# Bias-selection columns broadcast inside the matmul, and the expert-weight norm work rescheduled across the FFN front and routing

A Trainium2 kernel in raw Bass, reviewed for correctness before it was run.

## The reference

~~~python
import numpy as np
import jax
import jax.numpy as jnp
def _softmax(x, axis=-1):
    return jax.nn.softmax(x, axis=axis)
def _gelu(x):
    return jax.nn.gelu(x, approximate=True)
def _silu(x):
    return jax.nn.silu(x)
def _sigmoid(x):
    return jax.nn.sigmoid(x)
def _layernorm(x, axis=-1, eps=1e-05):
    m = jnp.mean(x, axis=axis, keepdims=True)
    v = jnp.var(x, axis=axis, keepdims=True)
    return (x - m) / jnp.sqrt(v + eps)
def _scatter_add(tgt, idx, src, axis=0):
    return tgt.at[idx].add(src)
def _segment_sum(src, seg, n):
    return jax.ops.segment_sum(src, seg, n)
kernel_name = 'mk_macaron_d1_jaxref_r8_9bcf20'
def setup_inputs(seed: int=0):
    np.random.seed(seed)
    _w = jnp.asarray
    def _L0_attn_setup():
        import jax, jax.numpy as jnp
        import numpy as np
        B, S, D = (4, 512, 256)
        IDENTITY_WEIGHT = 0.5
        ROT_DIM = D // 2
        def _layernorm(x, gamma, beta, eps=1e-05):
            mu = jnp.mean(x, axis=-1, keepdims=True)
            var = jnp.var(x, axis=-1, keepdims=True)
            return (x - mu) * jax.lax.rsqrt(var + eps) * gamma + beta
        def _rotary(t, rot_dim, theta=10000.0):
            seq = t.shape[-2]
            inv_freq = 1.0 / theta ** (jnp.arange(0, rot_dim, 2, dtype=jnp.float32) / rot_dim)
            freqs = jnp.arange(seq, dtype=jnp.float32)[:, None] * inv_freq[None, :]
            freqs = jnp.repeat(freqs, 2, axis=-1)
            cos, sin = (jnp.cos(freqs), jnp.sin(freqs))
            t_rot, t_pass = (t[..., :rot_dim], t[..., rot_dim:])
            x1, x2 = (t_rot[..., 0::2], t_rot[..., 1::2])
            rot_half = jnp.stack([-x2, x1], axis=-1).reshape(t_rot.shape)
            return jnp.concatenate([t_rot * cos + rot_half * sin, t_pass], axis=-1)
        def _cos_sim(x):
            return x / jnp.linalg.norm(x, axis=-1, keepdims=True)
        key = jax.random.key(seed)
        ks = jax.random.split(key, 3)
        scale = 0.02
        return {'X': jax.random.normal(ks[0], (B, S, D), jnp.float32), 'W_in': jax.random.normal(ks[1], (D, 3 * D), jnp.float32) * scale, 'b_in': jnp.zeros((3 * D,), jnp.float32), 'W_out': jax.random.normal(ks[2], (D, D), jnp.float32) * scale, 'b_out': jnp.zeros((D,), jnp.float32), 'gamma': jnp.ones((D,), jnp.float32), 'beta': jnp.zeros((D,), jnp.float32)}
    _L0_attn_in = _L0_attn_setup()
    def _L0_ffn_setup():
        import jax, jax.numpy as jnp
        import numpy as np
        ALPHA = 1.702
        LIMIT = 7.0
        TOP_K = 4
        B, S, H = (1, 128, 256)
        E, D = (16, 256)
        key = jax.random.key(seed)
        ks = jax.random.split(key, 7)
        s = 0.02
        return {'hidden_states': jax.random.normal(ks[0], (B, S, H), dtype=jnp.float32), 'router_weight': jax.random.normal(ks[1], (E, H), dtype=jnp.float32) * s, 'router_bias': jax.random.normal(ks[2], (E,), dtype=jnp.float32) * s, 'gate_up_proj': jax.random.normal(ks[3], (E, H, 2 * D), dtype=jnp.float32) * s, 'gate_up_proj_bias': jax.random.normal(ks[4], (E, 2 * D), dtype=jnp.float32) * s, 'down_proj': jax.random.normal(ks[5], (E, D, H), dtype=jnp.float32) * s, 'down_proj_bias': jax.random.normal(ks[6], (E, H), dtype=jnp.float32) * s}
    _L0_ffn_in = _L0_ffn_setup()
    _d = {'L0_attn_X': _L0_attn_in['X'], 'L0_attn_W_in': _L0_attn_in['W_in'], 'L0_attn_b_in': _L0_attn_in['b_in'], 'L0_attn_W_out': _L0_attn_in['W_out'], 'L0_attn_b_out': _L0_attn_in['b_out'], 'L0_attn_gamma': _L0_attn_in['gamma'], 'L0_attn_beta': _L0_attn_in['beta'], 'L0_ffn_router_weight': _L0_ffn_in['router_weight'], 'L0_ffn_router_bias': _L0_ffn_in['router_bias'], 'L0_ffn_gate_up_proj': _L0_ffn_in['gate_up_proj'], 'L0_ffn_gate_up_proj_bias': _L0_ffn_in['gate_up_proj_bias'], 'L0_ffn_down_proj': _L0_ffn_in['down_proj'], 'L0_ffn_down_proj_bias': _L0_ffn_in['down_proj_bias']}
    _x0 = _d['L0_attn_X']
    _d['L0_attn_X'] = jax.random.normal(jax.random.fold_in(jax.random.key(seed), 1), (8, 256, 256), dtype=_x0.dtype)
    del _x0
    return _d
def reference(L0_attn_X, L0_attn_W_in, L0_attn_b_in, L0_attn_W_out, L0_attn_b_out, L0_attn_gamma, L0_attn_beta, L0_ffn_router_weight, L0_ffn_router_bias, L0_ffn_gate_up_proj, L0_ffn_gate_up_proj_bias, L0_ffn_down_proj, L0_ffn_down_proj_bias):
    def _L0_attn_ref(X, W_in, b_in, W_out, b_out, gamma, beta):
        import jax, jax.numpy as jnp
        import numpy as np
        B, S, D = (4, 512, 256)
        IDENTITY_WEIGHT = 0.5
        ROT_DIM = D // 2
        def _layernorm(x, gamma, beta, eps=1e-05):
            mu = jnp.mean(x, axis=-1, keepdims=True)
            var = jnp.var(x, axis=-1, keepdims=True)
            return (x - mu) * jax.lax.rsqrt(var + eps) * gamma + beta
        def _rotary(t, rot_dim, theta=10000.0):
            seq = t.shape[-2]
            inv_freq = 1.0 / theta ** (jnp.arange(0, rot_dim, 2, dtype=jnp.float32) / rot_dim)
            freqs = jnp.arange(seq, dtype=jnp.float32)[:, None] * inv_freq[None, :]
            freqs = jnp.repeat(freqs, 2, axis=-1)
            cos, sin = (jnp.cos(freqs), jnp.sin(freqs))
            t_rot, t_pass = (t[..., :rot_dim], t[..., rot_dim:])
            x1, x2 = (t_rot[..., 0::2], t_rot[..., 1::2])
            rot_half = jnp.stack([-x2, x1], axis=-1).reshape(t_rot.shape)
            return jnp.concatenate([t_rot * cos + rot_half * sin, t_pass], axis=-1)
        def _cos_sim(x):
            return x / jnp.linalg.norm(x, axis=-1, keepdims=True)
        Xn = _layernorm(X, gamma, beta)
        QKV = Xn @ W_in + b_in
        Q, K, V = jnp.split(QKV, 3, axis=-1)
        K = _rotary(K, ROT_DIM)
        V = _rotary(V, ROT_DIM)
        A = jnp.sum(_cos_sim(K) * _cos_sim(V), axis=-2)
        A = (1.0 - IDENTITY_WEIGHT) * A + IDENTITY_WEIGHT
        Y = A[:, None, :] * Q
        Y = Y @ W_out + b_out
        return Y + X
    def _L0_ffn_ref(hidden_states, router_weight, router_bias, gate_up_proj, gate_up_proj_bias, down_proj, down_proj_bias):
        import jax, jax.numpy as jnp
        import numpy as np
        ALPHA = 1.702
        LIMIT = 7.0
        TOP_K = 4
        B, S, H = (1, 128, 256)
        E, D = (16, 256)
        batch, seq, hdim = hidden_states.shape
        x = hidden_states.reshape(-1, hdim)
        T = x.shape[0]
        logits = x @ router_weight.T + router_bias
        top_val, top_idx = jax.lax.top_k(logits, TOP_K)
        top_val = jax.nn.softmax(top_val, axis=-1)
        router_scores = jnp.zeros_like(logits).at[jnp.arange(T)[:, None], top_idx].set(top_val)
        gate_up = jnp.einsum('th,ehd->etd', x, gate_up_proj) + gate_up_proj_bias[:, None, :]
        gate = gate_up[..., ::2]
        up = gate_up[..., 1::2]
        gate = jnp.minimum(gate, LIMIT)
        up = jnp.clip(up, -LIMIT, LIMIT)
        glu = gate * jax.nn.sigmoid(gate * ALPHA)
        out = jnp.einsum('etd,edh->eth', (up + 1.0) * glu, down_proj) + down_proj_bias[:, None, :]
        out = out * router_scores.T[:, :, None]
        out = out.sum(axis=0)
        return out.reshape(batch, seq, hdim)
    x = L0_attn_X
    x = x + 0.5 * _L0_ffn_ref(_layernorm(x, axis=-1), L0_ffn_router_weight, L0_ffn_router_bias, L0_ffn_gate_up_proj, L0_ffn_gate_up_proj_bias, L0_ffn_down_proj, L0_ffn_down_proj_bias)
    x = x + _L0_attn_ref(_layernorm(x, axis=-1), L0_attn_W_in, L0_attn_b_in, L0_attn_W_out, L0_attn_b_out, L0_attn_gamma, L0_attn_beta)
    x = x + 0.5 * _L0_ffn_ref(_layernorm(x, axis=-1), L0_ffn_router_weight, L0_ffn_router_bias, L0_ffn_gate_up_proj, L0_ffn_gate_up_proj_bias, L0_ffn_down_proj, L0_ffn_down_proj_bias)
    return x
_drawn_inputs = setup_inputs
def setup_inputs(seed=0):
    import zlib
    import numpy as np
    out = dict(_drawn_inputs(seed))
    spreads = {'L0_attn_b_in': (0.0, 0.8),
     'L0_attn_b_out': (0.0, 0.1),
     'L0_attn_gamma': (1.0, 0.6),
     'L0_attn_beta': (0.0, 2.0)}
    factors = {'L0_ffn_router_weight': 2.804,
     'L0_ffn_router_bias': 26.545,
     'L0_ffn_gate_up_proj_bias': 33.988,
     'L0_ffn_down_proj_bias': 7.484}
    for name, (base, spread) in spreads.items():
        noise = np.random.default_rng([zlib.crc32(name.encode()), seed]).standard_normal(out[name].shape)
        drawn = base * np.exp(spread * noise) if base else spread * noise
        out[name] = jnp.asarray(drawn.astype(out[name].dtype))
    for name, factor in factors.items():
        out[name] = (out[name] * factor).astype(out[name].dtype)
    return out
~~~

## The kernel before

This version passed the check below.

Parts that the change does not touch are left out, as marked.

~~~python
from contextlib import ExitStack
import numpy as np
import concourse.bass as bass
from concourse import mybir
ALU = mybir.AluOpType
ACT = mybir.ActivationFunctionType
F32 = mybir.dt.float32
F16 = mybir.dt.float16
BF16 = mybir.dt.bfloat16
I32 = mybir.dt.int32
U32 = mybir.dt.uint32
AX_X = mybir.AxisListType.X
P = 128
BATCH, SEQ, D = 8, 256, 256
TOKENS = BATCH * SEQ
NT = TOKENS // P
GT = 4
NG = NT // GT
C = D // P
EXPERTS, TOP_K = 16, 4
HID = 256
GU = 2 * HID
UNROLL = 4
YL = 4
LATE = 2
TILES = TOKENS * TOP_K // P + EXPERTS - 1
LONG = 2 * UNROLL
TILES = -(-TILES // LONG) * LONG
ROT = D // 2
HALF = ROT // 2
LIMIT, ALPHA = 7.0, 1.702
EPS = 1e-5
BW = GU + D
BROWS = 3 * (EXPERTS + 1)
BCOL = (EXPERTS + 1) * BW // P
WE = C * GU + C * D
WB = EXPERTS // NG
GRAMS = WB * WE // P
GRAMS_AT = 4
SUMS_AT = GRAMS_AT + GRAMS // 2
BEFORE_STORES = (3, 5, 8, 10)
POOL_E = WB - 1
STEP_E = 2
H_SCALE = 256.0
XBUF = 3
CONST = {}
# ... lines 47 to 49 left out
CONST_W = sum(w for _, w in CONST.values())
PW = {"rw": (0, C * EXPERTS), "gamma": (C * EXPERTS, C), "beta": (C * EXPERTS + C, C), "bq": (C * EXPERTS + 2 * C, C)}
PW_W = C * EXPERTS + 3 * C
T_LIM, T_NLIM, T_S, T_ALPHA, T_HID, T_Y, T_W = range(7)
def macaron_kernel(nc, x, consts, consts16, rbias, pweights, w_in, w_out, w_exp, bias, out):
    x_v = x.rearrange("(i p) d -> p i d", p=P)
    out_v = out.rearrange("(i p) d -> p i d", p=P)
    xn_dram = nc.dram_tensor("xn_dram", [TOKENS, 2 * D], F16, kind="Internal").ap()
    y_dram = nc.dram_tensor("y_dram", [TOP_K * TOKENS + TILES * P, D], F32, kind="Internal").ap()
    y_v = y_dram[0:TOP_K * TOKENS, :].rearrange("(k i p) d -> p k i d", k=TOP_K, p=P)
    bias_dram = [nc.dram_tensor(f"bias_dram{w}", [3, (EXPERTS + 1) * w], BF16, kind="Internal").ap()
                 for w in (GU, D)]
    xn_v = xn_dram.rearrange("(i p) d -> p i d", p=P)
    with ExitStack() as ctx:
        def sb(name, shape, dt=F32):
            return ctx.enter_context(nc.sbuf_tensor(name, shape, dt))
        def sem(name):
            return ctx.enter_context(nc.semaphore(name))
        bank = [ctx.enter_context(nc.psum_tensor(f"bank{n}", [P, 512], F32)) for n in range(8)]
        wexp = sb("wexp", [P, EXPERTS, WE])
        w16 = wexp[:, :, :].bitcast(F16)
        biases = sb("biases", [P, BW], BF16)
        pick = sb("pick", [P, EXPERTS + 2, P], BF16)
        bkv, bout = biases[:, 0:2 * D], biases[:, 2 * D:BW]
        X = sb("X", [P, NT, D])
        xnT = sb("xnT", [P, 2, C, GT * P])
        win = sb("win", [P, C, 3 * D])
        wout = sb("wout", [P, C, D])
        cst = sb("cst", [P, CONST_W])
        rb = sb("rb", [P, EXPERTS])
        pw = sb("pw", [P, PW_W])
        xn = sb("xn", [P, XBUF, GT, D])
        xs = sb("xs", [P, 2, GT, 2 * D], F16)
        onesb = sb("onesb", [P, P], BF16)
        cst16 = sb("cst16", [P, 3 * P], F16)
        lowm, iota16, ident16 = cst16[:, 0:P], cst16[:, P:2 * P], cst16[:, 2 * P:3 * P]
        wdiag = sb("wdiag", [P, WB, P])
        wsq = sb("wsq", [P, EXPERTS])
        wtot = sb("wtot", [P, EXPERTS])
        wint = sb("wint", [P, 3, EXPERTS], I32)
        wscale = sb("wscale", [P, EXPERTS])
        winv = sb("winv", [P, EXPERTS])
        pickcol = sb("pickcol", [P, EXPERTS + 2])
        table = sb("table", [P, EXPERTS, T_W])
        cols = sb("cols", [P, 4, T_W])
        epsc = sb("epsc", [P, 1])
        stats = sb("stats", [P, 3, GT, 6])
        mv = sb("mv", [P, 3, GT, 2])
        rstd = sb("rstd", [P, 3, GT])
        tops = sb("tops", [P, NT, 8])
        wk = sb("wk", [P, NT, TOP_K])
        gidx = sb("gidx", [P, TILES], U32)
# ... lines 102 to 105 left out
        WORK = 24 * 256
        work = sb("work", [P, WORK])
        def wk_area(at, *shape):
            n = int(np.prod(shape))
            names = "abc"[:len(shape)]
# ... lines 111 to 152 left out
        RING = 8
# ... lines 154 to 170 left out
        BIAS_AT = WORK - 9 * BCOL // 2
# ... lines 172 to 174 left out
        bpart = wk_area(BIAS_AT + 3 * BCOL, 3 * BCOL // 2).bitcast(BF16).rearrange("p (n j) -> p n j", n=3)
        def const(name):
            at, w = CONST[name]
            return cst[:, at:at + w]
# ... lines 179 to 187 left out
        def pwt(name):
            at, w = PW[name]
            return pw[:, at:at + w]
        rw = pwt("rw").rearrange("p (c e) -> p c e", c=C)
        const_in, pw_in, attw_in = map(
            sem, ("const_in", "pw_in", "attw_in"))
        w_loaded = [sem(f"w_loaded{b}") for b in range(NG)]
        table_set, bias_split, bias_stored, bias_rows, ones_set = map(
            sem, ("table_set", "bias_split", "bias_stored", "bias_rows", "ones_set"))
        w_grams, w_diag, w_sums, w_scales, w_hi, w_scaled, w_lo, w_lo_dve, picks_set = map(
            sem, ("w_grams", "w_diag", "w_sums", "w_scales", "w_hi", "w_scaled", "w_lo", "w_lo_dve", "picks_set"))
        x_in = [sem(f"x_in{g}") for g in range(NG)]
        dve_step = sem("dve_step")
        out_stored = sem("out_stored")
        def signals(tag, names, **lists):
            one = {n: sem(f"{tag}_{n}") for n in names.split()}
            one.update({n: [sem(f"{tag}_{n}{m}") for m in range(count)] for n, count in lists.items()})
            return one
        FFN = ("var std xn xn_ps xnT logit_ps logit wexp_in wexp pre cnt_ps hot slot_hot tile_hot place_ps cols gcol scol ecol etile_ps "
               "etile gidx sidx xhi xlo xt_ps xt tcols gu_ps gate up prod sig hid ht_ps hid_hi hid_lo y_ps y")
# ... lines 208 to 213 left out
        def _(sp):
# ... lines 215 to 221 left out
            for e in range(EXPERTS):
                sp.dma_start(raw_places[e], w_exp[:, e, :]).then_inc(w_loaded[e // WB], 16)
                if e in BEFORE_STORES:
                    g = BEFORE_STORES.index(e)
                    sp.wait_ge(ffn[0]["xn_stored"][g % 2], 16 * (g // 2 + 1))
            sp.wait_ge(w_hi, EXPERTS)
            sp.wait_ge(w_lo_dve, NG)
            sp.dma_start(win[:, :, :], w_in).then_inc(attw_in, 16)
            sp.dma_start(wout[:, :, :], w_out).then_inc(attw_in, 16)
# ... lines 231 to 241 left out
            sp.wait_ge(out_stored, 16 * NT)
        @block.gpsimd
        def _(pool):
            nc.gpsimd.memset(onesb[:, :], 1.0).then_inc(ones_set, 1)
            nc.gpsimd.memset(epsc[:, :], EPS).then_inc(ones_set, 1)
            nc.gpsimd.memset(ones32, 1.0).then_inc(ones_set, 1)
            nc.gpsimd.memset(biases[:, :], 0.0).then_inc(ones_set, 1)
            def split_lo(s, g, xb):
                pool.wait_ge(s["xhi"], g + 1)
                nc.gpsimd.tensor_tensor(xs[:, g % 2, :, D:2 * D], xn[:, xb], xs[:, g % 2, :, 0:D],
                                        ALU.subtract).then_inc(s["xlo"], 1)
            def weights_lo(g):
                for e in range(g * WB, g * WB + POOL_E):
                    pool.wait_ge(w_scaled, g * POOL_E + e % WB + 1)
                    nc.gpsimd.tensor_tensor(w16[:, e, WE:2 * WE], raw_places[e], w16[:, e, 0:WE],
                                            ALU.subtract).then_inc(w_lo, 1)
            def make_picks():
                pool.wait_ge(table_set, 1)
                nc.gpsimd.tensor_copy(pick[:, :, :], pickcol[:, :].unsqueeze(2)
                                      .to_broadcast([P, EXPERTS + 2, P])).then_inc(picks_set, 1)
            def tile_hots(s):
                pool.wait_ge(const_in, 32)
                pool.wait_ge(s["hot"], 1)
                for n in range(2, TOP_K * NT, 3):
                    if n >= RING:
                        pool.wait_ge(s["place_ps"], n - RING + 1)
                    nc.gpsimd.tensor_scalar(tile_hot[:, n % RING, :], iota16[:, 0:TILES], jf[:, n:n + 1],
                                            const("tid1")[:, n % NT:n % NT + 1], ALU.is_equal,
                                            ALU.mult).then_inc(s["tile_hot_pool"], 1)
            def tile(s, j, u, lo):
                if lo + UNROLL < TILES:
                    pool.wait_ge(s["xt_ps"], j + 1)
                    gather(s, j + UNROLL, u)
                if lo >= LATE:
                    scatter(s, j - LATE, (u - LATE) % UNROLL, lo - LATE)
            def copy_cols(s, dst, src, signal, count):
                nc.gpsimd.tensor_copy(dst, src).then_inc(signal, 1)
                pool.wait_ge(signal, count)
                pool.sem_inc(s["cols"], 1)
            def gather(s, j, u):
                copy_cols(s, gcol[:, u:u + 1], gidx[:, bass.ds(j, 1)], s["gcol"], j + 1)
                nc.gpsimd.indirect_dma_start(
                    out=xg[:, u, :], out_offset=None, in_=xn_dram,
                    in_offset=bass.IndirectOffsetOnAxis(ap=gcol[:, u:u + 1], axis=0)).then_inc(s["gathered"][u], 16)
            def scatter(s, j, u, lo):
                if lo >= UNROLL:
                    pool.wait_ge(s["scattered"][u], 4 * j - 4 * u)
                pool.wait_ge(s["y"], j + 1)
                copy_cols(s, scol[:, u:u + 1], sidx[:, bass.ds(j, 1)], s["scol"], j + 1)
                nc.gpsimd.indirect_dma_start(
                    out=y_dram, out_offset=bass.IndirectOffsetOnAxis(ap=scol[:, u:u + 1], axis=0),
                    in_=yb[:, u, :], in_offset=None).then_inc(s["scattered"][u], 16)
            def bias_parts_to_rows():
                pool.wait_ge(bias_split, 1)
                sides = ((0, GU), (GU, D))
                for dram, (at, w) in zip(bias_dram, sides):
                    nc.gpsimd.dma_start(dram.rearrange("n (p j) -> p n j", p=P),
                                        bpart[:, :, BCOL * at // BW:BCOL * (at + w) // BW]).then_inc(bias_stored, 16)
                pool.wait_ge(bias_stored, 32)
                pool.wait_ge(ones_set, 4)
                for dram, (at, w) in zip(bias_dram, sides):
                    nc.gpsimd.dma_start(biases[0:BROWS, at:at + w],
                                        dram.rearrange("n (e w) -> (n e) w", w=w)).then_inc(bias_rows, 16)
            def attention(s, front):
                for g in range(NG + 1):
                    for t in range(GT):
# ... lines 308 to 310 left out
                        half = t % 2
                        pool.wait_ge(s["kv"], n + 1)
                        if n >= 2:
                            pool.wait_ge(s["kvprod"], n - 1)
                        k_and_v = kv[:, t, :].rearrange("p (m d) -> p m d", m=2)
                        sin = const("sin")[:, half * ROT:(half + 1) * ROT].unsqueeze(1).to_broadcast([P, 2, ROT])
                        nc.gpsimd.tensor_tensor(rots[:, n % 2, :].rearrange("p (m d) -> p m d", m=2),
                                                k_and_v[:, :, 0:ROT], sin, ALU.mult).then_inc(s["rots"], 1)
                        if t == 0 and g >= 2:
                            pool.wait_ge(s["a_ps"], g - 1)
                        nc.gpsimd.tensor_tensor(kvprod[:, t, ROT:D], k_and_v[:, 0, ROT:D], k_and_v[:, 1, ROT:D],
                                                ALU.mult).then_inc(s["kvpass"], 1)
                    if g < NG:
                        pool.wait_ge(s["xin"], g + 1)
                        for t in range(GT):
                            n = g * GT + t
# ... lines 327 to 330 left out
            for f in range(2):
                s = ffn[f]
                if f == 1:
                    attention(att, s)
                    tile_hots(s)
                else:
                    split_lo(s, 0, 0)
                    bias_parts_to_rows()
                    for g in range(1, NG):
                        split_lo(s, g, g % XBUF)
                    for g in range(NG):
                        weights_lo(g)
                    make_picks()
                pool.wait_ge(s["gidx"], 1)
                pool.wait_ge(s["sidx"], 1)
                for b in range(2):
                    pool.wait_ge(s["xn_stored"][b], 16 * NG // 2)
                for u in range(UNROLL):
                    gather(s, u, u)
                for u in range(2 * UNROLL):
                    tile(s, u, u % UNROLL, u)
                with pool.Fori(2 * UNROLL, TILES - 2 * UNROLL + 1, UNROLL) as j0:
                    for u in range(UNROLL):
                        tile(s, j0 + u, u, 2 * UNROLL)
# ... lines 355 to 359 left out
        def _(act):
# ... lines 361 to 372 left out
            def weights_hi(g):
                act.wait_ge(w_scales, g + 1)
                for e in range(g * WB, (g + 1) * WB):
                    b, n = divmod(e - STEP_E, WB)
                    if e >= STEP_E and n < POOL_E:
                        act.wait_ge(w_lo, b * POOL_E + n + 1)
                    elif e >= STEP_E:
                        act.wait_ge(w_lo_dve, b + 1)
                    nc.scalar.activation(w16[:, e, 0:WE], raw_places[e], ACT.Copy,
                                         scale=wscale[:, e:e + 1]).then_inc(w_hi, 1)
                    if e % WB < POOL_E:
                        act.wait_ge(w_hi, e + 1)
                        nc.scalar.activation(raw_places[e], raw_places[e], ACT.Copy,
                                             scale=wscale[:, e:e + 1]).then_inc(w_scaled, 1)
            def take_xnT(s, g, b, tb):
                for c in range(C):
# ... lines 389 to 444 left out
            def tile_loop(s):
                act.wait_ge(s["etile"], 1)
                act.wait_ge(table_set, 1)
                def experts_of(j, count):
                    return experts_into_registers(etile[0:1, bass.ds(j, count)], mybir.EngineType.Activation)
# ... lines 450 to 521 left out
        def _(pe):
            ident = const("ident")
            def group_transposes(s, g, b, xb):
                for c in range(C):
# ... lines 526 to 528 left out
                    mm.then_inc(s["xn_ps"], 1)
            def router(s, g, b, tb):
                pe.wait_ge(s["xnT"], C * (g + 1))
                for t in range(GT):
                    for c in range(C):
                        mm = nc.tensor.matmul(bank[b][:, t * EXPERTS:(t + 1) * EXPERTS],
                                              xnT[:, tb, c, t * P:(t + 1) * P], rw[:, c, :],
                                              start=(c == 0), stop=(c == C - 1))
                mm.then_inc(s["logit_ps"], 1)
            def ffn_front(s):
                for g in range(NG):
                    pe.wait_ge(s["xn"], g + 1)
                    if g >= 2:
                        pe.wait_ge(s["xnT"], C * (g - 1))
                    group_transposes(s, g, C * (g % 2), g % XBUF)
                    if g >= 2:
                        pe.wait_ge(s["logit"], g - 1)
                    if g == NG - 1:
                        weights_norms(0)
                    router(s, g, 4 + g % 2, g % 2)
                weights_norms(1)
            def gram(g, k):
                e, b = divmod(k, WE // P)
                if k == 0:
                    pe.wait_ge(w_loaded[g], 16 * WB)
                    if g >= 1:
                        pe.wait_ge(w_scales, g)
                block = raw_places[g * WB + e].bitcast(BF16).rearrange("p (b n two) -> p b n two", n=P,
                                                                      two=2)[:, b, :, 1]
                mm = nc.tensor.matmul(sums_bank(g)[:, e * P:(e + 1) * P], block, block,
                                      start=(b == 0), stop=(b == WE // P - 1))
                if k == GRAMS - 1:
                    mm.then_inc(w_grams, 1)
            def sum_partitions(g):
                pe.wait_ge(w_diag, g + 1)
                pe.wait_ge(ones_set, 3)
                nc.tensor.matmul(sums_bank(g)[:, 0:WB], ones32, wsq[:, g * WB:(g + 1) * WB],
                                 start=True, stop=True).then_inc(w_sums, 1)
            def weights_norms(g):
                for k in range(GRAMS):
                    gram(g, k)
                sum_partitions(g)
            def routing(s, first):
                pe.wait_ge(s["pre"], 1)
                nc.tensor.matmul(bank[6][:, 0:EXPERTS * NT], onesb[:, :], pre, start=True, stop=False)
                nc.tensor.matmul(bank[6][:, 0:EXPERTS * NT], lowm, mask, start=False, stop=True)
                nc.tensor.matmul(bank[6][:, EXPERTS * NT:EXPERTS * NT + EXPERTS], onesb[:, :],
                                 pre.rearrange("p (e i) -> p e i", e=EXPERTS)[:, :, NT - 1],
                                 start=True, stop=True).then_inc(s["cnt_ps"], 1)
                if first:
                    weights_norms(2)
                pe.wait_ge(s["ecol"], 1)
                nc.tensor.matmul(bank[6][0:1, 0:P], ecol, ident, start=True, stop=True).then_inc(s["etile_ps"], 1)
                for n in range(TOP_K * NT):
                    if first and GRAMS_AT <= n < SUMS_AT:
                        gram(3, 2 * (n - GRAMS_AT))
                        gram(3, 2 * (n - GRAMS_AT) + 1)
                    if first and n == SUMS_AT:
                        sum_partitions(3)
                    pe.wait_ge(s["slot_hot"], n + 1)
                    if first:
# ... lines 590 to 594 left out
                    k, i = divmod(n, NT)
                    nc.tensor.matmul(bank[7][:, k * TILES:(k + 1) * TILES], slot_hot[:, n % RING, :],
                                     tile_hot[:, n % RING, :], start=(i == 0),
                                     stop=(i == NT - 1)).then_inc(s["place_ps"], 1)
            def turn_x(s, j, u, lo):
                pe.wait_ge(s["gathered"][u], 4 * j - 4 * u + 16)
                if lo >= 2:
                    pe.wait_ge(s["xt"], j - 1)
                for c in range(2 * C):
                    mm = nc.tensor.transpose(turned(u % 2)[:, c * P:(c + 1) * P], xg[:, u, c * P:(c + 1) * P], ident16)
                mm.then_inc(s["xt_ps"], 1)
            def expert(w, e, at, n):
                return w16[:, bass.ds(e, 1), w * WE + at:w * WE + at + n].rearrange("p o n -> p (o n)")
            PARTS = ((0, 0), (0, 1), (1, 0))
            def bias_product(acc, e, at, w):
                nc.tensor.matmul(acc, pick[:, bass.ds(e, 1), :].rearrange("p o n -> p (o n)"), biases[:, at:at + w],
                                 start=True, stop=False)
            def gate_up(s, j, b, lo, e):
                if lo >= 2:
                    pe.wait_ge(s["up"], j - 1)
                acc = bank[2 + b][:, :]
                bias_product(acc, e, 0, GU)
                pe.wait_ge(s["xt"], j + 1)
                for c in range(C):
                    for x, w in PARTS:
                        mm = nc.tensor.matmul(acc, xT[:, b, x, c, :], expert(w, e, c * GU, GU),
                                              start=False, stop=(c == C - 1 and (x, w) == PARTS[-1]))
                mm.then_inc(s["gu_ps"], 1)
            def turn_h(s, j, b, lo):
# ... lines 624 to 646 left out
                if prv2:
                    down(s, j - 2, u % 2, lo - 2, e2)
            def experts_of(j, count):
                return experts_into_registers(etile[0:1, bass.ds(j, count)], mybir.EngineType.PE)
            def tile_loop(s, first):
                pe.wait_ge(s["etile"], 1)
                if first:
                    pe.wait_ge(w_lo, NG * POOL_E)
                    pe.wait_ge(w_lo_dve, NG)
                    pe.wait_ge(picks_set, 1)
                    pe.wait_ge(bias_rows, 32)
                turn_x(s, 0, 0, 0)
                e = experts_of(0, LONG)
                for u in range(LONG):
                    tile(s, u, u, True, u >= 1, u >= 2, u, e[u], e[u - 2] if u >= 2 else None)
                with pe.Fori(LONG, TILES - 2 * LONG + 1, LONG) as j0:
                    e = experts_of(j0 - 2, LONG + 2)
                    for u in range(LONG):
                        tile(s, j0 + u, u, True, True, True, LONG, e[u + 2], e[u])
                e = experts_of(TILES - LONG - 2, LONG + 2)
                for u in range(LONG):
                    j = TILES - LONG + u
                    tile(s, j, u, u < LONG - 1, True, True, j, e[u + 2], e[u])
                turn_h(s, TILES - 1, 1, TILES - 1)
                down(s, TILES - 2, 0, TILES - 2, e[LONG])
                down(s, TILES - 1, 1, TILES - 1, e[LONG + 1])
            def mix(s, g):
# ... lines 674 to 676 left out
                for b in range(2):
                    for c in range(C):
                        for h in range(2):
                            t = 2 * b + h
                            mm = nc.tensor.matmul(bank[4][:, 2 * b + c:2 * b + c + 1],
                                                  kvprod[:, t, c * P:(c + 1) * P], rkv[:, t:t + 1],
                                                  start=(h == 0), stop=(h == 1))
                mm.then_inc(s["a_ps"], 1)
            def project(s, g):
                for t in range(GT):
                    n = g * GT + t
                    if t % 2 == 0:
                        pe.wait_ge(s["aw"], 2 * g + t // 2 + 1)
                    if t == 0:
                        pe.wait_ge(s["qT"], C * (g + 1))
                    if n >= 1:
                        pe.wait_ge(s["x2"], n)
                    nc.tensor.matmul(bank[7][:, 0:D], pick[:, EXPERTS + 1, :], bout, start=True, stop=False)
                    for c in range(C):
                        mm = nc.tensor.matmul(bank[7][:, 0:D], qT[:, c, t * P:(t + 1) * P], aw[:, t // 2, c, :],
                                              start=False, stop=(c == C - 1))
                    mm.then_inc(s["o_ps"], 1)
            def keys_values(s, g):
                pe.wait_ge(s["xnT"], C * (g + 1))
                for t in range(GT):
                    n = g * GT + t
                    if n >= 2:
                        pe.wait_ge(s["kv"], n - 1)
                        pe.wait_ge(s["ssq"], 2 * (n - 1))
                    nc.tensor.matmul(bank[2 + n % 2][:, :], pick[:, EXPERTS, :], bkv, start=True, stop=False)
                    for c in range(C):
                        mm = nc.tensor.matmul(bank[2 + n % 2][:, :], xnT[:, 0, c, t * P:(t + 1) * P],
                                              win[:, c, D:3 * D], start=False, stop=(c == C - 1))
                    mm.then_inc(s["kv_ps"], 1)
            def queries(s, g):
                for m in range(C):
                    if g >= 1:
                        pe.wait_ge(s["qT"], C * (g - 1) + m + 1)
                    for c in range(C):
                        mm = nc.tensor.matmul(bank[5 + m][:, :], win[:, c, m * P:(m + 1) * P], xnT[:, 0, c, :],
                                              start=(c == 0), stop=(c == C - 1))
                    mm.then_inc(s["q_ps"], 1)
# ... lines 719 to 754 left out
        def _(dve):
            done = [0]
            V = nc.vector
            def step(ins):
                done[0] += 1
                ins.then_inc(dve_step, 1)
                return done[0]
            def settled(n=None):
                dve.wait_ge(dve_step, done[0] if n is None else n)
            def aggregate(s, b):
                settled()
# ... lines 766 to 771 left out
            def normalise(s, b, count, src, dst, signal):
# ... lines 773 to 776 left out
                for t in range(GT):
# ... lines 778 to 781 left out
                    else:
                        step(m)
            def top4(s, g, b):
                dve.wait_ge(s["logit_ps"], g + 1)
                V.tensor_tensor(logits[:, g * GT:(g + 1) * GT, :],
# ... lines 787 to 795 left out
            def ffn_front(s):
# ... lines 797 to 802 left out
                for g in range(NG):
                    if g + 1 < NG:
                        stats_of(g + 1)
                    if g >= XBUF:
                        dve.wait_ge(s["xlo"], g - XBUF + 1)
                        dve.wait_ge(s["xn_ps"], C * (g - XBUF + 1))
                    normalise(s, g % 2, g + 1, lambda t: X[:, g * GT + t, :], lambda t: xn[:, g % XBUF, t, :],
                              s["xn"])
                    if g >= 1:
                        top4(s, g - 1, 4 + (g - 1) % 2)
                scales(0)
                top4(s, NG - 1, 4 + (NG - 1) % 2)
                scales(1)
            def scales(g):
                a, b = g * WB, (g + 1) * WB
                dve.wait_ge(w_grams, g + 1)
                if g >= 1:
                    settled()
                step(V.tensor_tensor(wdiag[:, :, :], sums_bank(g)[:, :].rearrange("p (e n) -> p e n", e=WB),
                                     const("ident").unsqueeze(1).to_broadcast([P, WB, P]), ALU.mult))
                settled()
                V.tensor_reduce(wsq[:, a:b], wdiag[:, :, :], AX_X, ALU.add).then_inc(w_diag, 1)
                dve.wait_ge(w_sums, g + 1)
                step(V.tensor_copy(wtot[:, a:b], sums_bank(g)[:, 0:WB]))
                settled()
                step(V.tensor_scalar(wint[:, 0, a:b], wtot[:, a:b].bitcast(I32), 23, None, ALU.logical_shift_right))
                settled()
                step(V.tensor_scalar(wint[:, 1, a:b], wint[:, 0, a:b], 1.0, None, ALU.add))
                settled()
                step(V.tensor_scalar(wint[:, 2, a:b], wint[:, 1, a:b], 1, None, ALU.logical_shift_right))
# ... lines 833 to 839 left out
                V.tensor_scalar(wscale[:, a:b].bitcast(I32), wint[:, 2, a:b], 23, None,
                                ALU.logical_shift_left).then_inc(w_scales, 1)
            def weights_lo(g):
                e = (g + 1) * WB - 1
                dve.wait_ge(w_hi, e + 1)
                V.scalar_tensor_tensor(w16[:, e, WE:2 * WE], raw_places[e], wscale[:, e:e + 1], w16[:, e, 0:WE],
                                       ALU.mult, ALU.subtract).then_inc(w_lo_dve, 1)
            def make_table():
                dve.wait_ge(w_scales, NG)
                settled()
                for k, src, factor in ((T_LIM, wscale, LIMIT), (T_NLIM, wscale, -LIMIT), (T_S, wscale, 1.0),
                                       (T_ALPHA, winv, ALPHA), (T_Y, winv, 1 / H_SCALE)):
                    step(V.tensor_scalar(table[:, :, k], src[:, :], factor, None, ALU.mult))
                step(V.scalar_tensor_tensor(table[:, :, T_HID], winv[:, :], H_SCALE, winv[:, :], ALU.mult,
                                            ALU.mult))
                for at, factor in ((EXPERTS, 1.0), (EXPERTS + 1, 1 / H_SCALE)):
                    step(V.tensor_scalar(pickcol[:, at:at + 1], const("emask")[:, EXPERTS:EXPERTS + 1], factor, None,
                                         ALU.mult))
                V.tensor_tensor(pickcol[:, 0:EXPERTS], const("emask")[:, 0:EXPERTS], wscale[:, :],
                                ALU.mult).then_inc(table_set, 1)
            def split_biases():
                outputs = bsrc[:, BCOL * GU // BW:BCOL]
                step(V.tensor_scalar(outputs, outputs, H_SCALE, None, ALU.mult))
                settled()
                step(V.tensor_copy(bpart[:, 0, :], bsrc))
                settled()
                step(V.tensor_tensor(bres, bsrc, bpart[:, 0, :], ALU.subtract))
                settled()
# ... lines 868 to 872 left out
            def routing(s, first):
                settled()
                step(V.tensor_copy(topif[:, :, :], topi[:, :, 0:TOP_K]))
                V.tensor_tensor(wk[:, :, :], tops[:, :, 0:TOP_K],
                                tops[:, :, 0:1].to_broadcast([P, NT, TOP_K]), ALU.subtract).then_inc(s["wexp_in"], 1)
                settled()
                step(V.tensor_tensor(hot[:, :, :, :],
                                     const("iota").unsqueeze(1).unsqueeze(3)
                                     .to_broadcast([P, TOP_K, EXPERTS, NT]),
                                     topif.rearrange("p i k -> p k i").unsqueeze(2)
                                     .to_broadcast([P, TOP_K, EXPERTS, NT]), ALU.is_equal))
                settled()
                flat = hot.rearrange("p k e i -> p k (e i)")
                step(V.tensor_tensor(hot2, flat[:, 0:2, :], flat[:, 2:4, :], ALU.add))
                settled()
                step(V.tensor_tensor(mask, hot2[:, 0, :], hot2[:, 1, :], ALU.add))
                settled()
                V.tensor_tensor_scan(pre, const("seg"), mask, 0.0, ALU.mult, ALU.add).then_inc(s["pre"], 1)
                if first:
                    scales(2)
                    weights_lo(0)
                dve.wait_ge(s["cnt_ps"], 1)
                step(V.tensor_scalar(cnti, bank[6][:, EXPERTS * NT:EXPERTS * NT + EXPERTS], float(P - 1), None, ALU.add))
                settled()
                step(V.tensor_scalar(nt128, cnti, 7, 7, ALU.logical_shift_right, ALU.logical_shift_left))
                settled()
                step(V.tensor_tensor_scan(tend, onesb[:, 0:EXPERTS], nt128, 0.0, ALU.mult, ALU.add))
                settled()
                step(V.tensor_tensor(base, tend, nt128, ALU.subtract))
                settled()
                step(V.tensor_tensor(posall[:, :, :],
                                     bank[6][:, 0:EXPERTS * NT].rearrange("p (e i) -> p e i", e=EXPERTS),
                                     base.unsqueeze(2).to_broadcast([P, EXPERTS, NT]), ALU.add))
                settled()
                step(V.tensor_tensor(hotpos.rearrange("p k e i -> p k (e i)"), flat,
                                     posall.rearrange("p e i -> p (e i)").unsqueeze(1)
                                     .to_broadcast([P, TOP_K, EXPERTS * NT]), ALU.mult))
                step(V.tensor_scalar(ecmp, tend, const("part128"), None, ALU.is_le))
# ... lines 911 to 915 left out
                step(V.tensor_copy(posi, pos))
                V.tensor_scalar(ecol, ecol, float(EXPERTS - 1), None, ALU.min).then_inc(s["ecol"], 1)
                settled()
                step(V.tensor_scalar(ji, posi, 7, None, ALU.logical_shift_right))
                settled()
                V.tensor_copy(jf, ji).then_inc(s["hot"], 1)
                dve.wait_ge(s["hot"], 1)
                step(V.scalar_tensor_tensor(sf, jf, -float(P), pos, ALU.mult, ALU.add))
                settled()
                for n in range(TOP_K * NT):
                    if first and n == SUMS_AT:
                        scales(3)
                        make_table()
                        weights_lo(1)
                    if first and n == TOP_K * NT - GRAMS_AT:
                        weights_lo(2)
                    if n >= RING:
                        dve.wait_ge(s["place_ps"], n - RING + 1)
                    if first or n % 3 != 2:
                        V.tensor_scalar(tile_hot[:, n % RING, :], iota16[:, 0:TILES], jf[:, n:n + 1],
                                        const("tid1")[:, n % NT:n % NT + 1], ALU.is_equal,
                                        ALU.mult).then_inc(s["tile_hot"], 1)
                    V.tensor_scalar(slot_hot[:, n % RING, :], iota16, sf[:, n:n + 1], None,
                                    ALU.is_equal).then_inc(s["slot_hot"], 1)
                dve.wait_ge(s["wexp"], 1)
# ... lines 941 to 965 left out
            def tile(s, j, u, lo):
# ... lines 967 to 972 left out
                if lo >= 2:
                    dve.wait_ge(s["sig"], j - 1)
                V.tensor_scalar(gate[:, b], gu[:, 0:HID], col(T_LIM), None, ALU.min).then_inc(s["gate"], 1)
                V.tensor_scalar(up[:, b], gu[:, HID:GU], col(T_LIM), col(T_NLIM), ALU.min, ALU.max).then_inc(s["up"], 1)
                if lo >= 1:
# ... lines 978 to 1114 left out
def _constants():
# ... lines 1116 to 1121 left out
    put("iota", np.tile(np.arange(EXPERTS), (P, 1)))
    put("seg", np.tile((np.arange(EXPERTS * NT) % NT != 0), (P, 1)))
# ... lines 1124 to 1132 left out
    c16 = np.concatenate([(p[:, None] < p[None, :]) - 1.0, np.tile(p, (P, 1)), np.eye(P)], 1).astype(np.float16)
    return c, c16
def kernel(**inputs):
# ... lines 1136 to 1158 left out
    for name, v in sent.items():
        v = np.ascontiguousarray(v)
        arrays[f"in_{name}"] = v
        args.append(nc.dram_tensor(f"in_{name}", v.shape, mybir.dt.from_np(v.dtype), kind="ExternalInput").ap())
    args.append(nc.dram_tensor("out", [TOKENS, D], F32, kind="ExternalOutput").ap())
# ... lines 1164 to 1167 left out
~~~

## The change

The change drops the GpSimd expansion of the bias selectors. `pick` becomes an 18-column bf16 tensor that VectorE writes in `make_table`, and each bias matmul reads one column as its stationary operand through a step-0 broadcast. It also spreads the weight-norm work so that it fills idle TensorE time and stays off the routing critical path. The grams of group 0 run after the router of token group 1, group 1 moves to the start of routing, and `scales(2)` with the first `weights_lo` calls moves past the position arithmetic.

~~~diff
--- before.py
+++ after.py
@@ -68,9 +68,9 @@
         bank = [ctx.enter_context(nc.psum_tensor(f"bank{n}", [P, 512], F32)) for n in range(8)]
         wexp = sb("wexp", [P, EXPERTS, WE])
         w16 = wexp[:, :, :].bitcast(F16)
         biases = sb("biases", [P, BW], BF16)
-        pick = sb("pick", [P, EXPERTS + 2, P], BF16)
+        pick = sb("pick", [P, EXPERTS + 2], BF16)
         bkv, bout = biases[:, 0:2 * D], biases[:, 2 * D:BW]
         X = sb("X", [P, NT, D])
         xnT = sb("xnT", [P, 2, C, GT * P])
         win = sb("win", [P, C, 3 * D])
@@ -88,9 +88,8 @@
         wtot = sb("wtot", [P, EXPERTS])
         wint = sb("wint", [P, 3, EXPERTS], I32)
         wscale = sb("wscale", [P, EXPERTS])
         winv = sb("winv", [P, EXPERTS])
-        pickcol = sb("pickcol", [P, EXPERTS + 2])
         table = sb("table", [P, EXPERTS, T_W])
         cols = sb("cols", [P, 4, T_W])
         epsc = sb("epsc", [P, 1])
         stats = sb("stats", [P, 3, GT, 6])
@@ -193,10 +192,10 @@
             sem, ("const_in", "pw_in", "attw_in"))
         w_loaded = [sem(f"w_loaded{b}") for b in range(NG)]
         table_set, bias_split, bias_stored, bias_rows, ones_set = map(
             sem, ("table_set", "bias_split", "bias_stored", "bias_rows", "ones_set"))
-        w_grams, w_diag, w_sums, w_scales, w_hi, w_scaled, w_lo, w_lo_dve, picks_set = map(
-            sem, ("w_grams", "w_diag", "w_sums", "w_scales", "w_hi", "w_scaled", "w_lo", "w_lo_dve", "picks_set"))
+        w_grams, w_diag, w_sums, w_scales, w_hi, w_scaled, w_lo, w_lo_dve = map(
+            sem, ("w_grams", "w_diag", "w_sums", "w_scales", "w_hi", "w_scaled", "w_lo", "w_lo_dve"))
         x_in = [sem(f"x_in{g}") for g in range(NG)]
         dve_step = sem("dve_step")
         out_stored = sem("out_stored")
         def signals(tag, names, **lists):
@@ -254,12 +253,8 @@
                 for e in range(g * WB, g * WB + POOL_E):
                     pool.wait_ge(w_scaled, g * POOL_E + e % WB + 1)
                     nc.gpsimd.tensor_tensor(w16[:, e, WE:2 * WE], raw_places[e], w16[:, e, 0:WE],
                                             ALU.subtract).then_inc(w_lo, 1)
-            def make_picks():
-                pool.wait_ge(table_set, 1)
-                nc.gpsimd.tensor_copy(pick[:, :, :], pickcol[:, :].unsqueeze(2)
-                                      .to_broadcast([P, EXPERTS + 2, P])).then_inc(picks_set, 1)
             def tile_hots(s):
                 pool.wait_ge(const_in, 32)
                 pool.wait_ge(s["hot"], 1)
                 for n in range(2, TOP_K * NT, 3):
@@ -339,9 +334,8 @@
                     for g in range(1, NG):
                         split_lo(s, g, g % XBUF)
                     for g in range(NG):
                         weights_lo(g)
-                    make_picks()
                 pool.wait_ge(s["gidx"], 1)
                 pool.wait_ge(s["sidx"], 1)
                 for b in range(2):
                     pool.wait_ge(s["xn_stored"][b], 16 * NG // 2)
@@ -542,12 +536,14 @@
                         pe.wait_ge(s["xnT"], C * (g - 1))
                     group_transposes(s, g, C * (g % 2), g % XBUF)
                     if g >= 2:
                         pe.wait_ge(s["logit"], g - 1)
+                    router(s, g, 4 + g % 2, g % 2)
+                    if g == 1:
+                        for k in range(GRAMS):
+                            gram(0, k)
                     if g == NG - 1:
-                        weights_norms(0)
-                    router(s, g, 4 + g % 2, g % 2)
-                weights_norms(1)
+                        sum_partitions(0)
             def gram(g, k):
                 e, b = divmod(k, WE // P)
                 if k == 0:
                     pe.wait_ge(w_loaded[g], 16 * WB)
@@ -568,8 +564,10 @@
                 for k in range(GRAMS):
                     gram(g, k)
                 sum_partitions(g)
             def routing(s, first):
+                if first:
+                    weights_norms(1)
                 pe.wait_ge(s["pre"], 1)
                 nc.tensor.matmul(bank[6][:, 0:EXPERTS * NT], onesb[:, :], pre, start=True, stop=False)
                 nc.tensor.matmul(bank[6][:, 0:EXPERTS * NT], lowm, mask, start=False, stop=True)
                 nc.tensor.matmul(bank[6][:, EXPERTS * NT:EXPERTS * NT + EXPERTS], onesb[:, :],
@@ -606,9 +604,9 @@
             def expert(w, e, at, n):
                 return w16[:, bass.ds(e, 1), w * WE + at:w * WE + at + n].rearrange("p o n -> p (o n)")
             PARTS = ((0, 0), (0, 1), (1, 0))
             def bias_product(acc, e, at, w):
-                nc.tensor.matmul(acc, pick[:, bass.ds(e, 1), :].rearrange("p o n -> p (o n)"), biases[:, at:at + w],
+                nc.tensor.matmul(acc, pick[:, bass.ds(e, 1)].to_broadcast([P, P]), biases[:, at:at + w],
                                  start=True, stop=False)
             def gate_up(s, j, b, lo, e):
                 if lo >= 2:
                     pe.wait_ge(s["up"], j - 1)
@@ -652,9 +650,9 @@
                 pe.wait_ge(s["etile"], 1)
                 if first:
                     pe.wait_ge(w_lo, NG * POOL_E)
                     pe.wait_ge(w_lo_dve, NG)
-                    pe.wait_ge(picks_set, 1)
+                    pe.wait_ge(table_set, 1)
                     pe.wait_ge(bias_rows, 32)
                 turn_x(s, 0, 0, 0)
                 e = experts_of(0, LONG)
                 for u in range(LONG):
@@ -690,9 +688,9 @@
                     if t == 0:
                         pe.wait_ge(s["qT"], C * (g + 1))
                     if n >= 1:
                         pe.wait_ge(s["x2"], n)
-                    nc.tensor.matmul(bank[7][:, 0:D], pick[:, EXPERTS + 1, :], bout, start=True, stop=False)
+                    nc.tensor.matmul(bank[7][:, 0:D], pick[:, EXPERTS + 1:EXPERTS + 2].to_broadcast([P, P]), bout, start=True, stop=False)
                     for c in range(C):
                         mm = nc.tensor.matmul(bank[7][:, 0:D], qT[:, c, t * P:(t + 1) * P], aw[:, t // 2, c, :],
                                               start=False, stop=(c == C - 1))
                     mm.then_inc(s["o_ps"], 1)
@@ -702,9 +700,9 @@
                     n = g * GT + t
                     if n >= 2:
                         pe.wait_ge(s["kv"], n - 1)
                         pe.wait_ge(s["ssq"], 2 * (n - 1))
-                    nc.tensor.matmul(bank[2 + n % 2][:, :], pick[:, EXPERTS, :], bkv, start=True, stop=False)
+                    nc.tensor.matmul(bank[2 + n % 2][:, :], pick[:, EXPERTS:EXPERTS + 1].to_broadcast([P, P]), bkv, start=True, stop=False)
                     for c in range(C):
                         mm = nc.tensor.matmul(bank[2 + n % 2][:, :], xnT[:, 0, c, t * P:(t + 1) * P],
                                               win[:, c, D:3 * D], start=False, stop=(c == C - 1))
                     mm.then_inc(s["kv_ps"], 1)
@@ -809,11 +807,10 @@
                     normalise(s, g % 2, g + 1, lambda t: X[:, g * GT + t, :], lambda t: xn[:, g % XBUF, t, :],
                               s["xn"])
                     if g >= 1:
                         top4(s, g - 1, 4 + (g - 1) % 2)
+                top4(s, NG - 1, 4 + (NG - 1) % 2)
                 scales(0)
-                top4(s, NG - 1, 4 + (NG - 1) % 2)
-                scales(1)
             def scales(g):
                 a, b = g * WB, (g + 1) * WB
                 dve.wait_ge(w_grams, g + 1)
                 if g >= 1:
@@ -852,11 +849,11 @@
                     step(V.tensor_scalar(table[:, :, k], src[:, :], factor, None, ALU.mult))
                 step(V.scalar_tensor_tensor(table[:, :, T_HID], winv[:, :], H_SCALE, winv[:, :], ALU.mult,
                                             ALU.mult))
                 for at, factor in ((EXPERTS, 1.0), (EXPERTS + 1, 1 / H_SCALE)):
-                    step(V.tensor_scalar(pickcol[:, at:at + 1], const("emask")[:, EXPERTS:EXPERTS + 1], factor, None,
+                    step(V.tensor_scalar(pick[:, at:at + 1], const("emask")[:, EXPERTS:EXPERTS + 1], factor, None,
                                          ALU.mult))
-                V.tensor_tensor(pickcol[:, 0:EXPERTS], const("emask")[:, 0:EXPERTS], wscale[:, :],
+                V.tensor_tensor(pick[:, 0:EXPERTS], const("emask")[:, 0:EXPERTS], wscale[:, :],
                                 ALU.mult).then_inc(table_set, 1)
             def split_biases():
                 outputs = bsrc[:, BCOL * GU // BW:BCOL]
                 step(V.tensor_scalar(outputs, outputs, H_SCALE, None, ALU.mult))
@@ -888,10 +885,9 @@
                 step(V.tensor_tensor(mask, hot2[:, 0, :], hot2[:, 1, :], ALU.add))
                 settled()
                 V.tensor_tensor_scan(pre, const("seg"), mask, 0.0, ALU.mult, ALU.add).then_inc(s["pre"], 1)
                 if first:
-                    scales(2)
-                    weights_lo(0)
+                    scales(1)
                 dve.wait_ge(s["cnt_ps"], 1)
                 step(V.tensor_scalar(cnti, bank[6][:, EXPERTS * NT:EXPERTS * NT + EXPERTS], float(P - 1), None, ALU.add))
                 settled()
                 step(V.tensor_scalar(nt128, cnti, 7, 7, ALU.logical_shift_right, ALU.logical_shift_left))
@@ -921,12 +917,16 @@
                 V.tensor_copy(jf, ji).then_inc(s["hot"], 1)
                 dve.wait_ge(s["hot"], 1)
                 step(V.scalar_tensor_tensor(sf, jf, -float(P), pos, ALU.mult, ALU.add))
                 settled()
+                if first:
+                    scales(2)
+                    weights_lo(0)
                 for n in range(TOP_K * NT):
                     if first and n == SUMS_AT:
                         scales(3)
                         make_table()
+                    if first and n == SUMS_AT + 8:
                         weights_lo(1)
                     if first and n == TOP_K * NT - GRAMS_AT:
                         weights_lo(2)
                     if n >= RING:
~~~

## The check

The check is the build for the chip, then a run in the instruction-level simulator with its race detector on. The run must end, and the outputs must be finite and agree with the reference within bounds. The ways it can end:

A. it passes
B. a data race: two accesses to the same memory (SBUF, PSUM or DRAM) that nothing orders, a PSUM bank conflict among them
C. a semaphore race: a wait that different increments can meet, or an increment or clear that is not ordered with a wait and can change what the wait sees
D. deadlock or hang: instructions wait on each other for ever, whether the build finds the cycle, the simulator stops, or the run times out
E. NaN or inf turns up in an output or on the way
F. wrong values: finite, but they differ from the reference by more than the check allows
G. a read of memory that was never written or still holds another tile's data, or an access out of bounds
H. the build refuses the kernel: no space, an operand or instruction that the hardware rules do not allow, or a check of the builder such as low-precision accumulation
I. the chip stops the program with an error

## The review, before the run

**PSUM bank of the norms (least trusted).** `sums_bank(g)` is not shown, so its value has to be bounded from the version that passed.
- Group 2 cannot use bank 6, which then holds counts that VectorE has not read.
- Group 3 cannot use bank 7, where the place sums accumulate. It cannot use bank 6 either, because no TensorE wait covers the `etile` read.
- Group 0 must be in 0, 1, 6 or 7. The old point had no wait that freed banks 2 to 5.

The new code holds group 0's bank from `if g == 1:` until `scales(0)`. Banks 0 and 1 would therefore be overwritten by `group_transposes(2)`, while 6 or 7 is idle there.

Group 1 is the second sharp point. `weights_norms(1)` now precedes `pe.wait_ge(s["pre"], 1)`, and VectorE signals `pre` before `scales(1)`. After `sum_partitions(1)` nothing stops TensorE from writing `bank[6]` while VectorE runs `V.tensor_copy(wtot[:, a:b], sums_bank(g)[:, 0:WB])`. If `sums_bank(1)` is bank 6, that is a race; the Trainium skill's PSUM page says two engines on one bank and quadrant collide rather than wait.

If it is bank 7, the next writers are `gram(2)`, behind `w_scales >= 2`, and the place matmuls, behind `slot_hot`, which follows `scales(2)`. Both are safe. The wait `pe.wait_ge(w_scales, g)` suggests that consecutive groups share a bank. Bank 7 for groups 0 to 2 with another for group 3 fits every constraint.

**Deadlock, front.** TensorE runs `router(3)` and then `sum_partitions(0)`, which waits for `w_diag >= 1`. VectorE runs `top4(3)`, which needs `router(3)`, and then `scales(0)`, which needs grams finished at g = 1. There is no cycle. `w_loaded[0]` comes from DMAs 0 to 3, all issued before the Sync engine's first `xn_stored` wait.

**Deadlock, routing.**
- `pre` needs no TensorE work. `scales(1)` needs `w_grams >= 2` and `w_sums >= 2`, both produced before `cnt_ps`.
- VectorE reaches `scales(2)` after waiting only on `cnt_ps`. TensorE stands in `sum_partitions(2)` until then, and to reach `scales(2)` VectorE needs nothing that TensorE does after that point. The `ecol` signal is already up.
- `gram(3)` needs `w_scales >= 3`, given before `slot_hot` starts.

**Loop numbers.** GRAMS = 4·1536/128 = 48, SUMS_AT = 28 and the loop has 64 trips. `scales(3)` runs at 28, `weights_lo(1)` at 36 and `weights_lo(2)` at 60. ScalarE needs `w_lo_dve >= 2` only at expert 9, in `weights_hi(2)`, and trips 28 to 36 of TensorE and VectorE wait on nothing from ScalarE. `w_hi >= 12` at 60 can be met.

ScalarE's call order is partly hidden. A `weights_hi(0)` placed before `take_xnT` of group 3 would now close a cycle, but that placement is unlikely.

**`pick` ordering.** Columns 16 and 17 are written by earlier VectorE steps, and columns 0 to 15 by the instruction that increments `table_set`. TensorE waits `table_set >= 1` before its first tile. The old GpSimd copy relied on the same signal for the same columns. `pick` is written once, and the attention reads come later on TensorE. `picks_set` and `pickcol` are gone from every shown user.

**Broadcast operand.** `pick[:, bass.ds(e, 1)].to_broadcast([P, P])` keeps dim 0 as partitions and gives the free dim step 0. The Trainium skill's TensorE page gives a column-step range for fast weight load that includes 0. A bf16 start at any 2-byte offset is legal under the SBUF page's element-alignment rule. The builder's treatment of a stationary operand with step 0 and a register offset is the remaining doubt.

**Numerics.** The selector values are mask × power-of-two scale, or 1 and 1/256. The bf16 write is exact if the mask is 0/1, and it rounds as the old copy did. The accumulation order of the bias product is unchanged.

**VectorE hazards.** `scales(g)` calls `settled()` for g ≥ 1. `wdiag` is reused only after `w_sums`, which implies that the reduce finished. `sf` is settled before `scales(2)`.

**Work-area aliases.** Moving `weights_lo(0)` later puts its `w_hi` wait, one incidental path of order between VectorE and GpSimd's `bias_stored` DMAs, after the position arithmetic. This matters only if the position buffers overlap the bias tail. Space shrinks, so allocation is safe.

Chances: A 0.67, B 0.15, C 0.01, D 0.05, E 0.01, F 0.04, G 0.01, H 0.05, I 0.01.

Forecast: A

## The result

The version passed the check.

## Why

No tool message is shown beyond the pass, so the reasons come from the code, and some of them from elimination.

**The norms bank.** `sums_bank` is not printed. Group 0's sums are now live from the grams at `if g == 1:` until `scales(0)`. In between, `group_transposes(s, g, C * (g % 2), g % XBUF)` refills the banks from 0 and then those from 2, and `router(s, g, 4 + g % 2, g % 2)` rewrites 4 and 5. Sums held there would have been overwritten. The pass therefore points to bank 6 or 7 for group 0.

For group 1, nothing on TensorE stands between `sum_partitions(1)` and the first `bank[6]` matmul except the wait on `pre`, and VectorE signals `pre` before `scales(1)`. In bank 6, that matmul and `V.tensor_copy(wtot[:, a:b], sums_bank(g)[:, 0:WB])` would be unordered, which the race detector is there to catch. In bank 7 every next writer is held: `gram(2, 0)` by `pe.wait_ge(w_scales, g)`, and the place matmuls by `slot_hot`, first signalled after `scales(2)`. Bank 7 for groups 0 to 2 fits; the evidence does not prove it.

**Order in the front.** TensorE runs `router(3)` and then `sum_partitions(0)`, while VectorE runs `top4(s, NG - 1, ...)` and then `scales(0)`. Both orders were swapped together. Had `sum_partitions(0)` stayed ahead of `router(3)`, TensorE would wait for `w_diag` from `scales(0)`, while VectorE, earlier in its code at `top4(3)`, would wait for `logit_ps` from that router. That is a deadlock.

**Order in routing.** `weights_norms(1)` comes before `cnt_ps`, and `scales(1)` before VectorE's wait on `cnt_ps`. `scales(2)` now follows the position arithmetic. TensorE waits for it in `sum_partitions(2)`, after `cnt_ps` has been raised, so VectorE can reach it.

**The 64-trip loop.** GRAMS is 48, two per trip from trip 4, so `gram(3, 47)` runs on trip 27 and `scales(3)` on trip 28. Were `scales(3)` at trip 20, VectorE would wait for grams that TensorE issues only after `slot_hot` counts that VectorE had not yet raised. ScalarE needs `w_lo_dve` 1 at expert 5, 2 at expert 9 and 3 at expert 13. The calls before the loop, at trip 36 and at trip 60 supply them in that order, and each needs `w_hi` of only 4, 8 and 12.

**`pick`.** VectorE writes it once, and the instruction that signals `table_set` is the last writer. TensorE waits with `pe.wait_ge(table_set, 1)` before its first tile, and the attention reads follow on the same engine. Had the wait been deleted without this replacement, the bias matmul would have depended on waits for later VectorE signals, such as the `slot_hot` counts past trip 28, to come after the write. The pass shows that the build takes `pick[:, bass.ds(e, 1)].to_broadcast([P, P])` as a stationary operand. The scales are built by a 23-bit left shift, so they are powers of two. With a 0/1 mask, and with 1 and 1/256, direct bf16 writes lose nothing.

**Not settled.** ScalarE's call order, the waits in the left-out lines of the loop, the layout of `raw_places` and the contents of `emask` are not printed.

## On a chip

The Trainium skill's SBUF page lists measured 2-byte-aligned bf16 reads for VectorE, GpSimd and DMA but not for TensorE, and nothing shown runs a step-0 stationary operand at a register-held odd column on a chip. The simulator pass therefore leaves that load open, along with any timing gain from the new schedule (not run).

## The review in hindsight

The forecast was right. The deciding step was to bound the unprinted `sums_bank` from the orders that had to hold, and then to show that for bank 7 "the next writers are `gram(2)`, behind `w_scales >= 2`, and the place matmuls, behind `slot_hot`". Tracing both engines through the front and the routing answered the deadlock question between these two engines with lines and counts; ScalarE's hidden call order stayed open.

One reason was loose. The review said the old point "had no wait that freed banks 2 to 5". For bank 5, `pe.wait_ge(s["logit"], g - 1)` at g = 3 waits for 2, which by its name covers the bank's last reader. Bank 5 falls out for another reason: the old `router(3)` would have written it right after `sum_partitions(0)`, unordered with VectorE's copy. The conclusion stands.

The claim that trips 28 to 36 wait on nothing from ScalarE rested partly on left-out lines and could not be checked. It also overlooks the `w_hi` wait inside `weights_lo(1)` at trip 36, which is a wait on ScalarE and can be met.

## What to carry to other kernels

When work that uses a PSUM bank moves to another point in an engine's program, list every access to that bank by other work, from the last read before the new first write to the next write after the last read, and find the wait that orders each one. When a pair of handshakes moves on one engine, check that the partner engine's order moved with it or that the unmoved order closes no cycle, and recount the loop trips at which each side signals. When a staging copy is removed together with its semaphore, check that each reader waits on the producer that now writes the operand.
